# A change to a kernel

A Trainium2 kernel in raw Bass. Each change is traced through the code before it is run; then its result is given, and at the end why.

## The inputs

From the reference program:

~~~python
kernel_name = 'mk_vit_tower_cls_d4_tok_img768_r4_d547cc'
~~~

The reference program's inputs, by name, type and shape:

~~~text
x: float32 [8, 3, 128, 128]
cls_tok: float32 [1, 1, 192]
L0_tok_w_patch: float32 [768, 192]
L0_tok_b_patch: float32 [192]
L0_tok_g1: float32 [192]
L0_tok_beta1: float32 [192]
L0_tok_w_qkv: float32 [192, 2304]
L0_tok_w_out: float32 [768, 192]
L0_tok_b_out: float32 [192]
L0_tok_g2: float32 [192]
L0_tok_beta2: float32 [192]
L0_tok_w_ff1: float32 [192, 768]
L0_tok_b_ff1: float32 [768]
L0_tok_w_ff2: float32 [768, 192]
L0_tok_b_ff2: float32 [192]
L0_attn_Wq: float32 [192, 768]
L0_attn_Wk: float32 [192, 768]
L0_attn_Wv: float32 [192, 384]
L0_attn_Wg: float32 [192, 384]
L0_attn_Wo: float32 [384, 192]
L0_attn_gn_weight: float32 [384]
L0_attn_gn_bias: float32 [384]
L0_ffn_router_w: float32 [16, 192]
L0_ffn_w1: float32 [192, 3072]
L0_ffn_w2: float32 [3072, 192]
L1_attn_W_Q: float32 [12, 192, 64]
L1_attn_b_Q: float32 [12, 64]
L1_attn_W_K: float32 [12, 192, 64]
L1_attn_b_K: float32 [12, 64]
L1_attn_W_V: float32 [12, 192, 64]
L1_attn_b_V: float32 [12, 64]
L1_attn_W_O: float32 [12, 64, 192]
L1_attn_b_O: float32 [192]
L1_ffn_router_w: float32 [192, 8]
L1_ffn_w1: float32 [8, 192, 768]
L1_ffn_w2: float32 [8, 768, 192]
L2_attn_w_qkv: float32 [576, 192]
L2_attn_b_qkv: float32 [576]
L2_attn_w_proj: float32 [192, 192]
L2_attn_b_proj: float32 [192]
L2_ffn_fc1_w: float32 [768, 192]
L2_ffn_fc1_b: float32 [768]
L2_ffn_fc2_w: float32 [192, 768]
L2_ffn_fc2_b: float32 [192]
L2_ffn_gate_pair: float32 [6, 2, 192]
L2_ffn_atom_in_w: float32 [5, 768, 192]
L2_ffn_atom_in_b: float32 [5, 768]
L2_ffn_atom_out_w: float32 [5, 192, 768]
L2_ffn_atom_out_b: float32 [5, 192]
L2_ffn_balance_bias: float32 [6, 2]
L3_attn_w_q: float32 [8, 192, 96]
L3_attn_w_k: float32 [8, 192, 96]
L3_attn_w_v: float32 [8, 192, 96]
L3_attn_w_o: float32 [8, 96, 192]
L3_attn_rel_emb: float32 [8, 199, 96, 1]
L3_ffn_slots: float32 [64, 192]
L3_ffn_scale: float32 [64]
L3_ffn_fc1_weight: float32 [64, 192, 768]
L3_ffn_fc1_bias: float32 [64, 768]
L3_ffn_fc2_weight: float32 [64, 768, 192]
L3_ffn_fc2_bias: float32 [64, 192]
L3_ffn_norm_weight: float32 [192]
~~~

## The kernel

This version passes the check below. Parts that the changes do not touch are left out, as marked.

~~~python
from contextlib import ExitStack
import numpy as np
import concourse.bass as bass
from concourse import mybir
F32 = mybir.dt.float32
BF16 = mybir.dt.bfloat16
I32 = mybir.dt.int32
ALU = mybir.AluOpType
ACT = mybir.ActivationFunctionType
AX = mybir.AxisListType
B = 8
PATCHES = 64
T = PATCHES + 1
N = B * T
HALF = N // 2
D = 192
KC, KP = 2, 96
MLP = 768
HC = MLP // 128
SLOTS = 64
# ... lines 21 to 24 left out
ENTRY_TOK = 0
ENTRY_MOE0 = 1
ENTRY_MOE1 = ENTRY_MOE0 + 4
# ... lines 28 to 34 stand in the diff
    b_patch=2, cls=2, g1=2, beta1=2, g2=2, beta2=2, tok_b_out=2, tok_b_ff1=6, tok_b_ff2=2,
    gn_w=3, gn_b=3, router0=KC * E0, b_q=6, b_k=6, b_o=2, router1=KC * E1,
    b_qkv=9, b_proj=2, fc1_b=6, fc2_b=2, gate_pair=KC * 2 * NCLS, balance=2 * NCLS,
    atom_in_b=ATOMS * HC, atom_out_b=2 * KC * NCLS,
    norm_w=2, slots=D, slot_scale=1, slot_b1=SLOTS * HC, slot_b2=KC * SLOTS,
)
PACKS = dict(
    tok=dict(w_patch=6 * D, wq=KC * 768, wk=KC * 768, wv=KC * 768, wo=6 * D),
    ret=dict(wq=KC * 768, wk=KC * 768, wv=KC * 384, wg=KC * 384, wo=3 * D,
             cos_q=T, sin_q=T, cos_k=T, sin_k=T, mask=6 * T, perm=128),
    rope=dict(wq=KC * 768, wk=KC * 768, wv=KC * 768, wo=6 * D, b_v=768,
              cos=T, sin=T, causal=T, perm=128),
    quant=dict(w_qkv=9 * D, w_proj=KC * 384),
    rel=dict(wq=KC * 768, wk=KC * 768, wv=KC * 768, wo=8 * D, emb=12 * 96, flip=T),
)
def offsets(fields):
    at, out = 0, {}
# ... lines 52 to 55 left out
LAST = 99
class Signal:
    def __init__(self, sem):
        self.sem, self.base, self.total = sem, 0, 0
    def take(self, total):
        part = Signal(self.sem)
        part.base, part.total = self.base, total
        self.base += total
        return part
    def at(self, n):
        assert 1 <= n <= self.total, (n, self.total)
        return self.sem, self.base + n
class Order:
    def __init__(self, sem):
        self.sem, self.n = sem, 0
    def settle(self, eng, ins):
        self.n += 1
        ins.then_inc(self.sem, 1)
        eng.wait_ge(self.sem, self.n)
class Env:
# ... lines 76 to 81 stand in the diff
        ap = ap.unsqueeze(1)
    return ap.to_broadcast(list(shape))
def norm_stage(e, gamma=None, beta=None, center=True):
    h, xc, sq, xn, std = e.h, e.xc, e.sq, e.xn, e.std
    h_ready = e.h_ready
# ... lines 87 to 90 left out
    def tensor(pe):
        for r in h_ready:
# ... lines 93 to 120 left out
    def scalar(act):
        act.wait_ge(*xc_ready.at(1))
        act.activation(sq[:, :, :], xc[:, :, :], ACT.Square).then_inc(sq_ready.sem, 1)
        act.wait_ge(*var_ps.at(1))
        act.activation(halves(std[:, :]), e.ps[0:KP, 2:4, 0:HALF], ACT.Sqrt, bias=e.eps[0:KP, :],
                       scale=1.0 / D).then_inc(std_ready.sem, 1)
    e.add(tensor=tensor, vector=vector, scalar=scalar)
def project_stage(e, units, ready, pack=None):
# ... lines 129 to 135 left out
        for i, (rows, parts, _, _) in enumerate(units):
# ... lines 137 to 143 left out
    def scalar(act):
        for i in range(0, n, 2):
            rows, _, dst, bias = units[i]
            act.wait_ge(*ps_ready.at(i + 1))
            act.activation(halves(dst), e.ps[0:rows, 2 * (i % 4):2 * (i % 4) + 2, 0:HALF], ACT.Identity,
                           bias=0.0 if bias is None else bias).then_inc(by_act.sem, 1)
    def vector(dve):
        for i in range(1, n, 2):
            rows, _, dst, bias = units[i]
# ... lines 153 to 156 left out
            else:
                dve.tensor_scalar(halves(dst), src, bias, None, ALU.add).then_inc(by_dve.sem, 1)
    e.add(tensor=tensor, scalar=scalar, vector=vector)
def rotate_stage(e, units, perm, ready):
# ... lines 161 to 188 left out
    def scalar(act):
        for i in range(n):
# ... lines 191 to 194 left out
            bias = units[i][1]
            act.activation(halves(x[:, i % 2, :]), e.ps[:, 2 * (i % 2):2 * (i % 2) + 2, 0:HALF], ACT.Identity,
                           bias=0.0 if bias is None else bias).then_inc(x_sb.sem, 1)
# ... lines 198 to 218 left out
    e.add(tensor=tensor, scalar=scalar, gpsimd=gpsimd, vector=vector)
def attention_stage(e, kind, wv, ready, q_of, k_of, heads, dv, scale, t0=0, b_v=None, causal=None, bias=None,
# ... lines 221 to 251 left out
    def tensor(pe):
# ... lines 253 to 282 left out
        def outputs(b):
# ... lines 284 to 287 left out
            for i in range(hh):
                for par in range(2):
                    h = 2 * i + par
                    rows = slice(64 * par, 64 * par + 64) if paired else slice(0, dv)
# ... lines 292 to 302 left out
    def scalar(act):
        def values(b):
# ... lines 305 to 309 left out
            if b_v is None:
                act.activation(dst, src, ACT.Copy).then_inc(v_sb.sem, 1)
# ... lines 312 to 407 left out
    e.add(tensor=tensor, scalar=scalar, gpsimd=gpsimd, vector=vector)
def out_stage(e, parts, ready, bias=None):
# ... lines 410 to 427 left out
    e.add(tensor=tensor, vector=vector)
    e.h_ready = [added.at(1)]
def ffn_stage(e, first, entries, func, bias=None, out_bias=None, expert_of=None, ready=(), add=None):
    n = entries * HC
    up_ps, acted = e.sig["ffn_up"].take(n), e.sig["ffn_act"].take(n)
    gated = e.sig["ffn_gated"].take(n) if expert_of else None
    down, added = e.sig["ffn_down"].take(n), e.sig["h_ready"].take(1)
# ... lines 435 to 439 left out
    def tensor(pe):
# ... lines 441 to 443 left out
        def up(c):
            entry = first + c // HC
            if c % HC == 0:
                pe.wait_ge(e.up_loaded[entry % RING], 16 * (entry // RING + 1))
            if c >= 2:
                pe.wait_ge(*acted.at(c - 1))
            w = e.w_up[:, entry % RING, :].rearrange("p (k n) -> p k n", k=KC)
            for u in range(2):
                for k in range(KC):
                    last = pe.matmul(e.ps[:, 2 * (c % 2) + u, 0:HALF], w[:, k, 128 * (c % HC):128 * (c % HC) + 128],
                                     halves(e.xn[:, k, :])[:, u, :], start=(k == 0), stop=(k == KC - 1))
            last.then_inc(up_ps.sem, 1)
        def dn(c):
            entry = first + c // HC
            if c % HC == 0:
                pe.wait_ge(e.down_loaded[entry % RING], 16 * (entry // RING + 1))
            pe.wait_ge(*hidden_ready.at(c + 1))
            w = e.w_down[:, entry % RING, :].rearrange("p (c n) -> p c n", c=HC)
            for j in range(KC):
                for u in range(2):
                    last = pe.matmul(e.ps[0:KP, 4 + 2 * j + u, 0:HALF], w[:, c % HC, KP * j:KP * j + KP],
                                     halves(e.hid[:, c % 3, :])[:, u, :], start=(c == 0), stop=(c == n - 1))
            last.then_inc(down.sem, 1)
# ... lines 467 to 471 left out
    def scalar(act):
        for c in range(n):
            act.wait_ge(*up_ps.at(c + 1))
            if c >= 3:
                act.wait_ge(*down.at(c - 2))
            act.activation(halves(e.hid[:, c % 3, :]), e.ps[:, 2 * (c % 2):2 * (c % 2) + 2, 0:HALF], func,
                           bias=0.0 if bias is None else bias[:, c:c + 1]).then_inc(acted.sem, 1)
    def vector(dve):
        if expert_of:
            for c in range(n):
                dve.wait_ge(*acted.at(c + 1))
                dve.tensor_tensor(e.hid[:, c % 3, :], e.hid[:, c % 3, :], e.gates[:, expert_of(c), :], ALU.mult)\
                   .then_inc(gated.sem, 1)
        dve.wait_ge(*down.at(n))
# ... lines 486 to 494 left out
    e.add(tensor=tensor, scalar=scalar, vector=vector)
    e.h_ready = [added.at(1)]
# ... lines 497 to 548 left out
    e.add(tensor=tensor, scalar=scalar, vector=vector)
def build(nc, a, scratch, out):
    e = Env()
    e.scratch = scratch
    with ExitStack() as ctx:
        def sb(name, shape, dt=F32):
            return ctx.enter_context(nc.sbuf_tensor(name, shape, dt))
        def sem(name):
            return ctx.enter_context(nc.semaphore(name))
        res_at, res_n = offsets(RESIDENT)
        pack_at = {k: offsets(v) for k, v in PACKS.items()}
        res = sb("resident_sb", [128, res_n])
        pack_buf = [sb("pack_a", [128, max(pack_at[k][1] for k in ("tok", "rope", "rel"))]),
                    sb("pack_b", [128, max(pack_at[k][1] for k in ("ret", "quant"))])]
        def field(name, rows=128):
            at, n = res_at[name]
            return res[0:rows, at:at + n]
        def packed(stage, name, rows=128):
            at, n = pack_at[stage][0][name]
# ... lines 568 to 575 stand in the diff
        e.qT, e.kT, e.oT = big
        e.big = big
        work = sb("work", [128, 4680])
        e.work = work
        def part(at, rows, shape):
            n = 1
            for s in shape:
                n *= s
            names = " ".join(f"d{i}" for i in range(len(shape)))
            return work[0:rows, at:at + n].rearrange(f"p ({names}) -> p {names}",
                                                     **{f"d{i}": s for i, s in enumerate(shape)})
        e.part = part
        e.z = part(0, T, [2, 2, 390])
        e.pt = part(1560, T, [2, 2, 390])
        e.vb = part(3120, T, [2, 768])
# ... lines 591 to 595 left out
        e.mx, e.rs = sb("row_max", [T, 2, 6]), sb("row_sum", [T, 2, 2, 6])
        e.rt_p, e.rt_left = sb("rt_p", [T, B, E0]), sb("rt_left", [T, B, E0])
        e.rt_m8, e.rt_sum = sb("rt_m8", [T, B, 8]), sb("rt_sum", [T, B])
        e.eps = sb("eps", [128, 1])
        e.qs, e.qs2, e.qi = sb("q_scalars", [128, 64]), sb("q_scalars2", [128, 8]), sb("q_int", [128, 1], I32)[:, :]
        e.mx12, e.fi = sb("q_rows", [T, 2, 4, PADC]), sb("q_rows_int", [T, 4, PADC], I32)
        e.v16 = sb("q_values", [T, 768], BF16)
        e.emb_sum = sb("emb_sum", [86, 12])
        e.ps = ctx.enter_context(nc.psum_tensor("ps", [128, 8, 512], F32))
        names = """mean_ps xc_ready sq_ready var_ps std_ready xn_ready proj_ps proj_by_act proj_by_dve
            rot_ps rot_x rot_swapped rot_cosed rot_sined rot_turned
            att_v_ps att_v_sb att_s_ps att_s_read att_z att_p att_r att_pn att_pt_ps att_pt_sb att_o_ps att_o_sb
            att_fill out_ps h_ready ffn_up ffn_act ffn_gated ffn_down
            rt_ps rt_z rt_p rt_g rt_rep_ps rt_rep_sb""".split() + EXTRA_SIGNALS
        e.sig = {n: Signal(sem(n)) for n in names}
# ... lines 611 to 616 stand in the diff
        e.down_loaded = [sem(f"down_loaded{i}") for i in range(RING)]
        e.up_used, e.down_used = [], []
        progs = dict(tensor=[], vector=[], scalar=[], gpsimd=[], sync=[])
        def add(**k):
            for name, f in k.items():
                progs[name].append(f)
        e.add = add
        e.a = a
        e.nc = nc
        e.sem = sem
        e.sb = sb
        stages = ALL_STAGES[:LAST]
        def first_scalar(act):
            act.dma_start(pack_buf[1][:, 0:pack_at["ret"][1]], a["pack_ret"]).then_inc(e.pack_loaded[1], 16)
# ... lines 631 to 638 left out
        add(scalar=first_scalar, vector=first_vector, tensor=first_tensor, gpsimd=first_gpsimd)
        e.pack_uses = [1, 1]
        e.pack_buf, e.pack_at = pack_buf, pack_at
        e.h_ready = None
        for s in stages:
            s(e)
        h_ready = e.h_ready
        block = ctx.enter_context(nc.Block())
        @block.sync
        def _(sp):
# ... lines 649 to 655 stand in the diff
                if i >= RING:
                    sp.wait_ge(*e.down_used[i - RING])
                sp.dma_start(e.w_down[:, i % RING, :], a["ffn_down"][i]).then_inc(e.down_loaded[i % RING], 16)
            for f in progs["sync"]:
                f(sp)
            for r in h_ready:
                sp.wait_ge(*r)
            for slot in range(2):
                sp.wait_ge(e.pack_loaded[slot], 16 * e.pack_uses[slot])
            sp.dma_start(out, e.h[:, :, :]).then_inc(e.out_stored, 16)
            sp.wait_ge(e.out_stored, 16)
# ... lines 667 to 690 left out
    e.add(scalar=scalar)
def kc(ap, width):
    return lambda k, lo=0, hi=width: ap[:, k * width + lo:k * width + hi]
# ... lines 694 to 706 left out
    e.h_ready = e.projected
# ... lines 708 to 724 left out
    def add(dve, added):
        for j in range(KC):
            last = dve.scalar_tensor_tensor(
                out=halves(e.h[:, j, :]), in0=e.ps[0:KP, 4 + 2 * j:6 + 2 * j, 0:HALF],
                scalar=e.field("tok_b_ff2")[0:KP, j:j + 1], in1=halves(e.h[:, j, :]), op0=ALU.add, op1=ALU.add)
        e.dve_order.settle(dve, last)
        hv = e.h[:, :, :].rearrange("p k (b t) -> p k b t", t=T)
        dve.tensor_copy(hv[:, :, :, 0], e.field("cls", KP).unsqueeze(2).to_broadcast([KP, KC, B]))\
           .then_inc(added.sem, 1)
# ... lines 734 to 794 left out
    e.add(tensor=tensor, scalar=scalar, vector=vector)
# ... lines 796 to 829 left out
    ffn_stage(e, ENTRY_MOE1, E1, ACT.Gelu, expert_of=lambda c: c // HC, ready=[e.gated])
# ... lines 831 to 833 left out
def stage_quant(e):
# ... lines 835 to 838 left out
    at = [e.pack_at["quant"][1]]
    def ints(rows, n):
        lo = at[0]
# ... lines 842 to 858 left out
    s_att, negx0, x15, invx0, tmpi, half = col1(53), col1(54), col1(55), col1(56), col1(57), col1(58)
    pre, s_ctx, ratio_c = col1(59), col1(60), col1(61)
# ... lines 861 to 867 left out
    def w_vector(dve):
# ... lines 869 to 887 left out
        dve.tensor_copy(wpT, ps16(3)[:, 0:PADC * D]).then_inc(wT_sb.sem, 1)
# ... lines 889 to 906 left out
    e.add(vector=w_vector, tensor=w_tensor)
    norm_stage(e)
    x_ready = e.xn_ready
    def peak_gpsimd(i):
        def gpsimd(pool):
            pool.wait_ge(*peak.at(i))
            pool.partition_all_reduce(red, mx1, 128, bass.bass_isa.ReduceOp.max).then_inc(peaked.sem, 1)
        return gpsimd
    def x_vector(dve):
# ... lines 916 to 923 left out
        round16(dve, x_int.rearrange("p (k n) -> p k n", k=KC), e.xc[:, :, :]).then_inc(xint_ready.sem, 1)
# ... lines 925 to 928 left out
        dve.tensor_copy(half, s_x).then_inc(bint_ready.sem, 1)
    bint_ready = e.sig["q_bint"].take(1)
    e.add(vector=x_vector, gpsimd=peak_gpsimd(1))
# ... lines 932 to 961 left out
    e.add(vector=r_vector, gpsimd=peak_gpsimd(2))
# ... lines 963 to 1013 left out
    def scalar(act):
        act.wait_ge(*q16_ready.at(1))
        for b in range(B):
# ... lines 1017 to 1022 left out
            act.activation(r_, r_, ACT.Identity, bias=negx0[0:T, :], scale=0.5).then_inc(sg["v"].sem, 1)
# ... lines 1024 to 1079 left out
    e.add(tensor=tensor, scalar=scalar, gpsimd=gpsimd, vector=vector)
    c16_ready = e.sig["q_c16"].take(1)
    def c_vector(dve):
# ... lines 1083 to 1097 left out
        for j in range(KC):
            last = dve.tensor_scalar(halves(e.xc[:, j, :]), e.ps[0:KP, 2 * j:2 * j + 2, 0:HALF],
                                     bint_p[:, j:j + 1], out_s[:, j:j + 1], ALU.add, ALU.mult)
        dve_do(dve, last)
        dve.tensor_tensor(e.h[:, :, :], e.h[:, :, :], e.xc[:, :, :], ALU.add).then_inc(added.sem, 1)
    out_ps, added = e.sig["out_ps"].take(1), e.sig["h_ready"].take(1)
    def c_tensor(pe):
# ... lines 1105 to 1107 left out
                for c in range(PADC):
                    last = pe.matmul(e.ps[0:KP, 2 * j + u, 0:HALF], wpT[:, KP * (KC * c + j):KP * (KC * c + j) + KP],
                                     ctx16[:, c, u * HALF:(u + 1) * HALF], start=(c == 0), stop=(c == PADC - 1))
# ... lines 1111 to 1116 stand in the diff
    R = 2
    do = lambda dve, ins: e.dve_order.settle(dve, ins)
    cl = e.part(1600, KP, [KC, NCLS, B])
    prod = e.part(1700, KP, [KC, R, NCLS, B])
    c2 = e.part(1900, KP, [KC, NC_TOK])
    gw = e.field("gate_pair", KP).rearrange("p (k r n) -> p k r n", k=KC, r=R)
    gw2 = e.part(2000, KP, [KC, R * NCLS])
    lens = e.part(2030, 128, [NC_TOK + R * NCLS])
    lg = e.part(2100, 128, [R, NCLS, B])
    m = e.part(2200, 128, [NCLS, B])
    gate = e.part(2300, 128, [R, NCLS, B])
    H = [e.part(2400 + 288 * r, 128, [HC, NCLS, B]) for r in range(R)]
    pre = [e.part(3000 + 288 * i, 128, [HC, NCLS, B]) for i in range(2)]
    res = [e.part(3600 + 96 * r, KP, [KC, NCLS, B]) for r in range(R)]
# ... lines 1131 to 1136 left out
        for src, lo, n in ((prod.rearrange("p k r n b -> p k (r n b)"), 0, 96), (c2, 96, 48), (gw2, 144, 12)):
# ... lines 1138 to 1165 left out
        both = lambda ap: ap.unsqueeze(1).to_broadcast([128, R, NCLS, B])
# ... lines 1167 to 1174 left out
    e.add(tensor=g_tensor, scalar=g_scalar, vector=g_vector)
# ... lines 1176 to 1184 left out
    up, pre_ready, acted = e.sig["a_up"].take(ATOMS), e.sig["a_pre"].take(ATOMS), e.sig["a_act"].take(ATOMS)
    down, added = e.sig["a_down"].take(ATOMS), e.sig["h_ready"].take(1)
# ... lines 1187 to 1190 left out
    def tensor(pe):
        for a in range(ATOMS):
            entry = ENTRY_ATOM + a
            pe.wait_ge(e.up_loaded[entry % RING], 16 * (entry // RING + 1))
# ... lines 1195 to 1201 left out
            last.then_inc(up.sem, 1)
        pe.wait_ge(*acted.at(ATOMS))
        for a in range(ATOMS):
            entry = ENTRY_ATOM + a
            pe.wait_ge(e.down_loaded[entry % RING], 16 * (entry // RING + 1))
# ... lines 1207 to 1213 left out
            last.then_inc(down.sem, 1)
    def scalar(act):
        for a in range(ATOMS):
            act.wait_ge(*pre_ready.at(a + 1))
            route = 0 if a < 3 else 1
            act.activation(H[route][:, :, classes(a), :], pre[a % 2][:, :, classes(a), :], ACT.Gelu)\
               .then_inc(acted.sem, 1)
    def vector(dve):
        bias = e.field("atom_in_b").rearrange("p (a c) -> p a c", a=ATOMS)
        for a in range(ATOMS):
            dve.wait_ge(*up.at(a + 1))
            if a >= 2:
                dve.wait_ge(*acted.at(a - 1))
# ... lines 1227 to 1230 left out
        dve.wait_ge(*down.at(ATOMS))
# ... lines 1232 to 1239 left out
    e.add(tensor=tensor, scalar=scalar, vector=vector)
    e.h_ready = [added.at(1)]
def stage_rel_attn(e):
# ... lines 1243 to 1246 left out
    bias = e.zf[0:T, :, 0:4 * T]
# ... lines 1248 to 1258 left out
    def b_scalar(act):
# ... lines 1260 to 1264 left out
        act.dma_start(hankel, bass.AP(e.scratch.tensor, 0, [[1, T], [W, 8], [1, T]])).then_inc(e.hankel_loaded, 16)
# ... lines 1266 to 1272 left out
    e.add(vector=b_vector, scalar=b_scalar, tensor=b_tensor)
# ... lines 1274 to 1278 left out
    attention_stage(e, "biased", lambda k, g: wv(k, 384 * g, 384 * g + 384), e.projected,
                    attn_qk(e.qT, 96), attn_qk(e.kT, 96), 8, 96, 96 ** -0.5, bias=bias)
    wo = e.packed("rel", "wo", 96).rearrange("p (h n) -> p h n", h=8)
    out_stage(e, [((lambda j, c=c: wo[:, c, KP * j:KP * j + KP]), (lambda u, c=c: halves(e.oT[0:96, c, :])[:, u, :]))
                  for c in range(8)], [e.attended])
def stage_slots(e):
    norm_stage(e)
# ... lines 1286 to 1292 stand in the diff
    dispT = e.big[1][0:T, 2, 0:S * B].rearrange("p (b s) -> p b s", b=B)
    combT = e.big[1][0:S, 3, :].rearrange("p (b t) -> p b t", b=B)
    xrow = e.big[1][0:T, 4:7, :].rearrange("p c n -> p (c n)")[:, 0:B * D]
    yrow = e.big[2][0:S, 0:3, :].rearrange("p c n -> p (c n)")[:, 0:B * D]
# ... lines 1297 to 1303 stand in the diff
    def ones_sum(pe, src, bank):
        for u in range(2):
            for k in range(KC):
# ... lines 1307 to 1309 left out
    def tensor(pe):
        pe.wait_ge(*s["slr"].at(1))
        for k in range(KC):
            last = pe.transpose(e.ps[0:KP, 7, k * S:k * S + S], sl[:, k * KP:(k + 1) * KP], e.ident[0:S, 0:S])
# ... lines 1314 to 1319 left out
        for b in range(B):
            for k in range(KC):
                last = pe.transpose(e.ps[0:T, 4 + b // 2, (b % 2) * D + k * KP:(b % 2) * D + k * KP + KP],
                                    xr[:, k, b * T:b * T + T], e.ident[0:KP, 0:KP])
        pe.wait_ge(*s["tok"].at(1))
        for u in range(2):
            for k in range(KC):
                pe.matmul(e.ps[0:S, u, 0:HALF], slT[:, k, :], halves(tok[:, k, :])[:, u, :],
                          start=(k == 0), stop=(k == KC - 1))
        for b in range(B):
            for k in range(KC):
                last = pe.matmul(e.ps[0:T, 2, b * S:b * S + S], tok[:, k, b * T:b * T + T], slT[:, k, :],
# ... lines 1332 to 1334 left out
        for b in range(B):
            pe.transpose(e.ps[0:T, 3, b * S:b * S + S], disp[:, b, :], e.ident[0:S, 0:S])
        for b in range(B):
# ... lines 1338 to 1346 stand in the diff
        act.wait_ge(*s["sl2"].at(1))
        act.activation(sn[:, 1:2], sn[:, 0:1], ACT.Sqrt).then_inc(s["sln"].sem, 1)
        act.wait_ge(*x_ready)
        act.activation(e.sq[:, :, :], e.xn[:, :, :], ACT.Square).then_inc(s["ms_sq"].sem, 1)
        act.wait_ge(*s["ms_ps"].at(1))
        act.activation(halves(e.std[:, :]), e.ps[0:KP, 0:2, 0:HALF], ACT.Sqrt, bias=e.eps[0:KP, :], scale=1.0 / D)\
# ... lines 1353 to 1360 left out
    def vector(dve):
# ... lines 1362 to 1382 left out
        dve.tensor_tensor(tok, xr, e.std[:, :].unsqueeze(1).to_broadcast([KP, KC, N]), ALU.mult).then_inc(s["tok"].sem, 1)
# ... lines 1384 to 1389 left out
        dve.tensor_tensor(disp.rearrange("p (u b) t -> p u b t", u=2), lgd,
                          md.rearrange("p (u b) -> p u b", u=2).unsqueeze(3).to_broadcast([S, 2, B // 2, T]),
                          ALU.subtract)
        dve.tensor_tensor(comb, lgc, mc.unsqueeze(2).to_broadcast([T, B, S]), ALU.subtract).then_inc(s["z"].sem, 1)
        dve.tensor_copy(xrow.rearrange("p (q n) -> p q n", q=4), e.ps[0:T, 4:8, 0:2 * D])
# ... lines 1395 to 1399 left out
        dve.tensor_tensor(disp, disp, sd.unsqueeze(2).to_broadcast([S, B, T]), ALU.mult)
        dve.tensor_tensor(comb, comb, sc.unsqueeze(2).to_broadcast([T, B, S]), ALU.mult).then_inc(s["w"].sem, 1)
        dve.wait_ge(*s["t_ps"].at(1))
# ... lines 1403 to 1508 stand in the diff
                                    y2[:, k, :, b], e.ident[0:KP, 0:KP])
        last.then_inc(turned.sem, 1)
        pe.wait_ge(*rows_sb.at(1))
        for j in range(KC):
            for b in range(B):
                last = pe.matmul(e.ps[0:KP, 4 + 2 * j + b // 4, (b % 4) * T:(b % 4) * T + T],
                                 yrow[:, b * D + j * KP:b * D + j * KP + KP], combT[:, b, :], start=True, stop=True)
        last.then_inc(out_ps.sem, 1)
    def o_vector(dve):
        dve.wait_ge(*turned.at(1))
        dve.tensor_copy(yrow.rearrange("p (q n) -> p q n", q=4), e.ps[0:S, 0:4, 0:2 * D]).then_inc(rows_sb.sem, 1)
        dve.wait_ge(*out_ps.at(1))
        for j in range(KC):
            last = dve.tensor_tensor(halves(e.h[:, j, :]), e.ps[0:KP, 4 + 2 * j:6 + 2 * j, 0:HALF],
                                     halves(e.h[:, j, :]), ALU.add)
# ... lines 1524 to 1537 stand in the diff
    at, n = offsets(fields)
    out = np.zeros((128, n), np.float32)
    for name, v in values.items():
        lo, width = at[name]
        v = v.reshape(v.shape[0], -1)
        assert v.shape[1] == width, (name, v.shape, width)
        out[0:v.shape[0], lo:lo + width] = v
    assert set(values) == set(fields), set(fields) ^ set(values)
    return out
def constant_tables():
    f = np.float32
    pos = np.arange(T, dtype=f)
    half = 64
    inv = f(1.0) / f(10000.0) ** (np.arange(half, dtype=f) / f(half))
# ... lines 1552 to 1574 left out
def host_layout(i):
    i = {k: np.asarray(v) for k, v in i.items()}
    c = constant_tables()
    def rows(w, p=KP):
# ... lines 1579 to 1593 left out
    a["resident"] = pack_fields(RESIDENT, dict(
        ones=np.ones((128, 128)), ident=np.eye(128), group_ones=c["group_ones"],
        b_patch=col(i["L0_tok_b_patch"], KP), cls=col(i["cls_tok"].reshape(-1), KP),
# ... lines 1597 to 1600 left out
        router0=rows(i["L0_ffn_router_w"].T), b_q=col(i["L1_attn_b_Q"][:, rope].reshape(-1), 128),
        b_k=col(i["L1_attn_b_K"][:, rope].reshape(-1), 128), b_o=col(i["L1_attn_b_O"], KP),
        router1=rows(i["L1_ffn_router_w"]), b_qkv=col(padded_b.reshape(-1), 128),
        b_proj=col(i["L2_attn_b_proj"], KP), fc1_b=col(i["L2_ffn_fc1_b"], 128), fc2_b=col(i["L2_ffn_fc2_b"], KP),
        gate_pair=i["L2_ffn_gate_pair"].reshape(NCLS, 2, KC, KP).transpose(3, 2, 1, 0),
        balance=np.broadcast_to(i["L2_ffn_balance_bias"].T.reshape(1, 2 * NCLS), (128, 2 * NCLS)),
# ... lines 1607 to 1613 stand in the diff
        w_patch=rows(i["L0_tok_w_patch"], 128), wq=rows(wqkv[:, 0:768]), wk=rows(wqkv[:, 768:1536]),
        wv=rows(wqkv[:, 1536:]), wo=rows(i["L0_tok_w_out"], 128)))
    a["pack_ret"] = pack_fields(PACKS["ret"], dict(
        wq=rows(i["L0_attn_Wq"]), wk=rows(i["L0_attn_Wk"]), wv=rows(i["L0_attn_Wv"]), wg=rows(i["L0_attn_Wg"]),
        wo=rows(i["L0_attn_Wo"], 128), cos_q=c["cos_q"], sin_q=c["sin_q"], cos_k=c["cos_k"], sin_k=c["sin_k"],
        mask=c["mask"], perm=c["swap64"]))
    a["pack_rope"] = pack_fields(PACKS["rope"], dict(
        wq=rows(heads(i["L1_attn_W_Q"][:, :, rope])), wk=rows(heads(i["L1_attn_W_K"][:, :, rope])),
        wv=rows(heads(i["L1_attn_W_V"])), wo=rows(i["L1_attn_W_O"].reshape(768, D), 128),
        b_v=np.broadcast_to(i["L1_attn_b_V"].reshape(1, 768), (T, 768)), cos=c["cos"], sin=c["sin"],
        causal=c["causal"], perm=c["swap32"]))
    a["pack_quant"] = pack_fields(PACKS["quant"], dict(
        w_qkv=rows(padded.reshape(9 * 128, D), 128), w_proj=rows(padded_p.reshape(D, 384))))
    a["pack_rel"] = pack_fields(PACKS["rel"], dict(
        wq=rows(heads(i["L3_attn_w_q"])), wk=rows(heads(i["L3_attn_w_k"])), wv=rows(heads(i["L3_attn_w_v"])),
        wo=i["L3_attn_w_o"].transpose(1, 0, 2), emb=emb, flip=np.eye(T)[::-1]))
    x = i["x"].reshape(B, 3, 8, 16, 8, 16).transpose(3, 5, 1, 0, 2, 4).reshape(768, B, PATCHES)
    full = np.zeros((768, B, T), np.float32)
# ... lines 1632 to 1642 stand in the diff
    from concourse.bass_utils import run_bass_kernel_spmd
    arrays = host_layout(inputs)
    nc = bacc.Bacc("TRN2", target_bir_lowering=False, num_devices=1)
# ... lines 1646 to 1651 left out
    return np.ascontiguousarray(got.transpose(2, 1, 0).reshape(B, T, D))
~~~

## The check

Each version is built for the chip and then run in the instruction-level simulator with its race detector on. The run must end, and the outputs must be finite and agree with the reference within bounds. A version can fail by a data race, a semaphore race, a deadlock, NaN or inf, wrong values, a read of memory that it has not written, or a refusal by the build. The simulator fills memory that was never written with NaN and refuses most reads of bytes that still belong to an earlier tile. The race detector takes semaphore waits and drains, with what follows from them, as order. Queue order serves between TensorE's matmuls and transposes, except in the row-tile case below; on another engine it does not order a compute instruction's write after an earlier compute instruction's read, whatever the distance. It also counts as data races, when nothing orders them, two engines on one PSUM bank and 32-partition quadrant, reads included; two matmuls from different row tiles of one tiling mode into one bank and quadrant; and two Pool instructions in which different Q7 cores both read or both write the same 16 partitions, the cores being counted from each operand's start partition. A wait on an engine's compute instruction covers its earlier compute instructions. Most reads of SBUF or PSUM bytes last written under another tensor's name are refused, padding included.

## Change 1, to the kernel above

~~~diff
--- before.py
+++ after.py
@@ -28,7 +28,8 @@
 ENTRY_FC = ENTRY_MOE1 + E1
 ENTRY_ATOM = ENTRY_FC + 1
 ENTRY_SLOT = ENTRY_ATOM + ATOMS
-ENTRIES = ENTRY_SLOT + SLOTS
+ENTRIES = ENTRY_SLOT
+UNIT = 3 * MLP
 RING = 4
 RESIDENT = dict(
     ones=128, ident=128, group_ones=128,
@@ -76,6 +77,8 @@
     pass
 def halves(ap):
     return ap.rearrange("p (u n) -> p u n", u=2)
+def strided(ap, offset, *dims):
+    return bass.AP(ap.tensor, ap.offset + offset, [list(ap.ap[0])] + [list(d) for d in dims])
 def over_images(table, shape):
     ap = table
     for _ in shape[1:-1]:
@@ -568,8 +571,12 @@
             return pack_buf[("tok", "ret", "rope", "quant", "rel").index(stage) % 2][0:rows, at:at + n]
         e.field, e.packed = field, packed
         e.ones, e.ident = field("ones"), field("ident")
-        e.w_up = sb("w_up", [KP, RING, KC * MLP])
+        w_up = sb("w_up", [128, RING, KC * MLP])
+        e.w_up = w_up[0:KP, :, :]
         e.w_down = sb("w_down", [128, RING, HC * D])
+        flat = [w_up[:, :, :].rearrange("p r n -> p (r n)"), e.w_down[:, :, :].rearrange("p r n -> p (r n)"),
+                pack_buf[1], pack_buf[0]]
+        e.slot_places = [f[:, UNIT * p:UNIT * p + UNIT] for f in flat for p in range(2)]
         e.h, e.xn, e.xc, e.sq = (sb(n, [KP, KC, N]) for n in ("h", "xn", "xc", "sq"))
         e.std = sb("std", [KP, N])
         big = [sb(n, [128, 8, N]) for n in ("q_or_gates", "k_or_gates", "o_or_patches")]
@@ -611,6 +618,7 @@
         e.dve_order, e.act_order, e.pool_order = Order(sem("dve_order")), Order(sem("act_order")), Order(sem("pool_order"))
         e.res_loaded, e.out_stored = sem("res_loaded"), sem("out_stored")
         e.x_loaded = sem("x_loaded")
+        e.slot_zeroed, e.slot_loaded = sem("slot_zeroed"), [sem(f"slot_loaded{n}") for n in range(8)]
         e.scratch_written, e.hankel_loaded = sem("scratch_written"), sem("hankel_loaded")
         e.pack_loaded = [sem("pack_a_loaded"), sem("pack_b_loaded")]
         e.up_loaded = [sem(f"up_loaded{i}") for i in range(RING)]
@@ -649,7 +657,7 @@
             sp.dma_start(res[:, :], a["resident"]).then_inc(e.res_loaded, 16)
             sp.dma_start(e.oT[:, 0:6, :], a["patches"]).then_inc(e.x_loaded, 16)
             sp.dma_start(pack_buf[0][:, 0:pack_at["tok"][1]], a["pack_tok"]).then_inc(e.pack_loaded[0], 16)
-            for i in range(min(len(e.up_used) + (RING if SLOT_STAGES else 0), ENTRIES)):
+            for i in range(len(e.up_used)):
                 if i >= RING:
                     sp.wait_ge(*e.up_used[i - RING])
                 sp.dma_start(e.w_up[:, i % RING, :], a["ffn_up"][i]).then_inc(e.up_loaded[i % RING], 16)
@@ -1111,6 +1119,7 @@
         last.then_inc(out_ps.sem, 1)
     e.add(vector=c_vector, gpsimd=peak_gpsimd(3), tensor=c_tensor)
     e.h_ready = [added.at(1)]
+    e.pack_b_free = e.h_ready
 def stage_routes(e):
     norm_stage(e)
     x_ready = e.xn_ready
@@ -1286,7 +1295,7 @@
     do = lambda dve, ins: e.dve_order.settle(dve, ins)
     S = SLOTS
     xr, tok = e.big[0][0:KP, 0:2, :], e.big[0][0:KP, 2:4, :]
-    yT = e.big[0][0:KP, 4:6, 0:S * B].rearrange("p k (s b) -> p k s b", b=B)
+    ytop, ybot = e.big[0][:, 4, 0:S * B], e.big[0][:, 5, 0:S * B // 2]
     y2 = e.big[0][0:KP, 6:8, 0:S * B].rearrange("p k (s b) -> p k s b", b=B)
     disp = e.big[1][0:S, 0, :].rearrange("p (b t) -> p b t", b=B)
     comb = e.big[1][0:T, 1, 0:S * B].rearrange("p (b s) -> p b s", b=B)
@@ -1297,7 +1306,6 @@
     sl, sl2, slT = e.part(0, S, [D]), e.part(192, S, [D]), e.part(384, KP, [KC, S])
     sn = e.part(520, S, [2])
     mb, sb_ = e.part(530, T, [2, B]), e.part(550, T, [2, B])
-    hb, hg = e.part(600, 128, [2, HC, B]), e.part(700, 128, [2, HC, B])
     names = "sl2 sln slr slt_ps slt_sb ms_sq ms_ps ms_std xr l_sq l_ps l_n tok lg_ps z p w t_ps t_sb y_ps y_sb".split()
     s = {n: e.sig["so_" + n].take(1) for n in names}
     x_ready = e.xn_ready
@@ -1338,9 +1346,9 @@
             last = pe.transpose(e.ps[0:S, b // 4, (b % 4) * T:(b % 4) * T + T], comb[:, b, :], e.ident[0:T, 0:T])
         last.then_inc(s["t_ps"].sem, 1)
         pe.wait_ge(*s["t_sb"].at(1))
-        for k in range(KC):
+        for lo, m in ((0, 128), (128, 64)):
             for b in range(B):
-                last = pe.matmul(e.ps[0:KP, 4 + k, b * S:b * S + S], xrow[:, b * D + k * KP:b * D + k * KP + KP],
+                last = pe.matmul(e.ps[0:m, 4 + lo // 128, b * S:b * S + S], xrow[:, b * D + lo:b * D + lo + m],
                                  dispT[:, b, :], start=True, stop=True)
         last.then_inc(s["y_ps"].sem, 1)
     def scalar(act):
@@ -1403,106 +1411,179 @@
         dve.tensor_copy(combT.rearrange("p (u b) t -> p u b t", u=2), e.ps[0:S, 0:2, 0:HALF].rearrange("p u (b t) -> p u b t", t=T))
         dve.tensor_copy(dispT, e.ps[0:T, 3, 0:S * B].rearrange("p (b s) -> p b s", b=B)).then_inc(s["t_sb"].sem, 1)
         dve.wait_ge(*s["y_ps"].at(1))
-        for k in range(KC):
-            last = dve.tensor_copy(yT[:, k], e.ps[0:KP, 4 + k, 0:S * B].rearrange("p (b s) -> p s b", b=B))
+        dve.tensor_copy(ytop.rearrange("p (s b) -> p s b", b=B), e.ps[:, 4, 0:S * B].rearrange("p (b s) -> p s b", b=B))
+        for half in range(2):
+            last = dve.tensor_copy(ybot[64 * half:64 * half + 64].rearrange("p (s b) -> p s b", b=B),
+                                   e.ps[0:64, 5, 0:S * B].rearrange("p (b s o) -> p o s b", b=B, o=2)[:, half])
         last.then_inc(s["y_sb"].sem, 1)
     e.add(tensor=tensor, scalar=scalar, vector=vector)
-    up, pre, acted = e.sig["sl_up"], e.sig["sl_pre"], e.sig["sl_act"]
-    down, out = e.sig["sl_down"], e.sig["sl_out"]
-    place = lambda u: (ENTRY_SLOT + u) % RING
-    loads = lambda u: (ENTRY_SLOT + u) // RING
-    GROUPS = SLOTS // RING
-    b1 = e.field("slot_b1").rearrange("p (s c) -> p s c", c=HC)
+    GS = 4
+    GR = GS * B
+    GROUPS = S // GS
+    sig = {n: e.sig["sl_" + n] for n in "stat up h turn1 pre act down y turn2 out".split()}
+    place = e.slot_places
+    b1 = e.field("slot_b1").rearrange("p (c s) -> p c s", c=HC)
     b2 = e.field("slot_b2", KP).rearrange("p (k s) -> p k s", k=KC)
-    def grouped(eng, body, last_body=None):
-        body(0)
-        with eng.Fori(1, GROUPS - 1) as i:
-            body(i)
-        (last_body or body)(GROUPS - 1)
-    def looped(i):
-        return not isinstance(i, int)
+    stat = e.part(600, 128, [2, 6, GR])
+    gel = e.part(1000, 128, [2, GS, HC, GR])
+    preb = e.part(2600, 128, [2, HC * GR])
+    hrow = e.part(3000, GR, [2, MLP])
+    yo = e.xc[0:GR, 0, 0:2 * D].rearrange("p (t n) -> p t n", t=2)
+    freed = list(e.h_ready)
+    def turns(eng, body):
+        body(0, False)
+        with eng.Fori(1, GROUPS // 2 - 1) as i:
+            body(i, False)
+        body(GROUPS // 2 - 1, True)
+    def since(eng, signal, n):
+        if not isinstance(n, int) or n > 0:
+            eng.wait_ge(signal.sem, n)
+    def slot_gpsimd(pool):
+        for r in freed:
+            pool.wait_ge(*r)
+        pool.memset(stat, 0.0)
+        pool.memset(gel, 0.0).then_inc(e.slot_zeroed, 1)
+        pool.wait_ge(e.slot_zeroed, 1)
+        pool.wait_ge(*s["y_sb"].at(1))
+        def body(i, final):
+            for v in range(2):
+                g = 2 * i + v
+                since(pool, sig["up"], 2 * g - 2)
+                f = stat[:, v].rearrange("p m r -> p (m r)")
+                pool.tensor_copy(strided(f, 0, [40, GS], [1, B]), ytop[:, bass.ds(g * GR, GR)].rearrange("p (u b) -> p u b", b=B))\
+                    .then_inc(sig["stat"].sem, 1)
+                for half in range(2):
+                    rows = slice(64 * half, 64 * half + 64)
+                    pool.wait_ge(sig["stat"].sem, 3 * g + half + 1)
+                    pool.tensor_copy(strided(f[rows], GS * GR + half * B, [48, 2], [1, B]),
+                                     ybot[rows, bass.ds(g * 2 * B, 2 * B)].rearrange("p (u b) -> p u b", b=B))\
+                        .then_inc(sig["stat"].sem, 1)
+                pool.wait_ge(sig["stat"].sem, 3 * g + 3)
+        turns(pool, body)
     def slot_tensor(pe):
-        pe.wait_ge(*s["y_sb"].at(1))
-        def do_up(i, u):
-            if looped(i) or RING * i + u >= 2:
-                pe.wait_ge(pre.sem, RING * i + u - 1)
-            p = place(u)
-            pe.wait_ge(e.up_loaded[p], 16 * (i + loads(u) + 1))
-            w = e.w_up[:, p, :].rearrange("p (k n) -> p k n", k=KC)
-            y = e.big[0][0:KP, 4:6, bass.ds((RING * i + u) * B, B)]
+        def up(i, v, p):
+            g = 2 * i + v
+            if p == 0:
+                pe.wait_ge(sig["stat"].sem, 3 * g + 3)
+                since(pe, sig["h"], g - 1)
+            pe.wait_ge(e.slot_loaded[4 * v + p], 16 * (i + 1))
+            w = place[4 * v + p].rearrange("p (m n) -> p m n", m=3)
+            for m, part in enumerate((2 * p, 2 * p + 1, GS + p)):
+                for n in range(2):
+                    last = pe.matmul(e.ps[0:GR, 2 * v + n, 0:384], stat[:, v, part, :], w[:, m, 384 * n:384 * n + 384],
+                                     start=(p == 0 and m == 0), stop=(p == 1 and m == 2))
+            last.then_inc(sig["up"].sem, 1)
+        def turn1(i, v):
+            g = 2 * i + v
+            pe.wait_ge(sig["h"].sem, g + 1)
+            since(pe, sig["pre"], g)
             for c in range(HC):
-                for k in range(KC):
-                    last = pe.matmul(e.ps[:, u % 2, B * c:B * c + B], w[:, k, 128 * c:128 * c + 128], y[:, k, :],
-                                     start=(k == 0), stop=(k == KC - 1))
-            last.then_inc(up.sem, 1)
-        def do_down(i, u):
-            p = place(u)
-            pe.wait_ge(e.down_loaded[p], 16 * (i + loads(u) + 1))
-            pe.wait_ge(acted.sem, RING * i + u + 1)
-            if looped(i) or RING * i + u >= 2:
-                pe.wait_ge(out.sem, RING * i + u - 1)
-            w = e.w_down[:, p, :].rearrange("p (c n) -> p c n", c=HC)
-            for j in range(KC):
-                for c in range(HC):
-                    last = pe.matmul(e.ps[0:KP, 2 + u % 2, B * j:B * j + B], w[:, c, KP * j:KP * j + KP],
-                                     hg[:, u % 2, c, :], start=(c == 0), stop=(c == HC - 1))
-            last.then_inc(down.sem, 1)
-        def body(i, final=False):
-            for u in range(RING):
-                if u + 1 < RING:
-                    do_up(i, u + 1)
-                elif not final:
-                    do_up(i + 1, 0)
-                do_down(i, u)
-        do_up(0, 0)
-        grouped(pe, body, lambda i: body(i, True))
+                last = pe.matmul(e.ps[:, 4, GR * c:GR * c + GR], hrow[:, v, 128 * c:128 * c + 128],
+                                 e.ident[0:GR, 0:GR], start=True, stop=True)
+            last.then_inc(sig["turn1"].sem, 1)
+        def dn(i, v):
+            g = 2 * i + v
+            pe.wait_ge(sig["act"].sem, g + 1)
+            since(pe, sig["y"], g - 1)
+            for p in range(2):
+                pe.wait_ge(e.slot_loaded[4 * v + 2 + p], 16 * (i + 1))
+                w = place[4 * v + 2 + p].rearrange("p (u c n) -> p u c n", u=2, c=HC)
+                for u in range(2):
+                    for c in range(HC):
+                        last = pe.matmul(e.ps[0:GR, 5 + v, 0:D], gel[:, v, 2 * p + u, c, :], w[:, u, c, :],
+                                         start=(p == 0 and u == 0 and c == 0), stop=(p == 1 and u == 1 and c == HC - 1))
+                last.then_inc(sig["down"].sem, 1)
+        def turn2(i, v):
+            g = 2 * i + v
+            pe.wait_ge(sig["y"].sem, g + 1)
+            since(pe, sig["out"], g)
+            for k in range(KC):
+                last = pe.matmul(e.ps[0:KP, 7, GR * k:GR * k + GR], yo[:, v, KP * k:KP * k + KP],
+                                 e.ident[0:GR, 0:GR], start=True, stop=True)
+            last.then_inc(sig["turn2"].sem, 1)
+        def body(i, final):
+            for v in range(2):
+                nxt = (i, 1) if v == 0 else (i + 1, 0)
+                more = v == 0 or not final
+                if more:
+                    up(*nxt, 0)
+                turn1(i, v)
+                if v == 1:
+                    turn2(i, 0)
+                elif not isinstance(i, int) or i != 0:
+                    turn2(i - 1, 1)
+                if more:
+                    up(*nxt, 1)
+                dn(i, v)
+        up(0, 0, 0)
+        up(0, 0, 1)
+        turns(pe, body)
+        turn2(GROUPS // 2 - 1, 1)
     def slot_scalar(act):
-        def body(i):
-            for u in range(RING):
-                act.wait_ge(pre.sem, RING * i + u + 1)
-                if looped(i) or RING * i + u >= 2:
-                    act.wait_ge(down.sem, RING * i + u - 1)
-                act.activation(hg[:, u % 2], hb[:, u % 2], ACT.Gelu).then_inc(acted.sem, 1)
-        grouped(act, body)
+        def body(i, final):
+            for v in range(2):
+                g = 2 * i + v
+                act.wait_ge(sig["up"].sem, 2 * g + 2)
+                since(act, sig["turn1"], g - 1)
+                act.activation(hrow[:, v].rearrange("p (n m) -> p n m", n=2), e.ps[0:GR, 2 * v:2 * v + 2, 0:384],
+                               ACT.Copy).then_inc(sig["h"].sem, 1)
+                act.wait_ge(sig["pre"].sem, g + 1)
+                since(act, sig["down"], 2 * g - 2)
+                out = strided(gel[:, v].rearrange("p u c r -> p (u c r)"), 0, [GR, HC], [HC * GR + B, GS], [1, B])
+                act.activation(out, preb[:, v].rearrange("p (c u b) -> p c u b", c=HC, u=GS), ACT.Gelu)\
+                   .then_inc(sig["act"].sem, 1)
+        act.wait_ge(e.slot_zeroed, 1)
+        turns(act, body)
     def slot_vector(dve):
-        def do_pre(i, u):
-            dve.wait_ge(up.sem, RING * i + u + 1)
-            if looped(i) or RING * i + u >= 2:
-                dve.wait_ge(acted.sem, RING * i + u - 1)
-            bias = b1[:, bass.ds(RING * i + u, 1), :].rearrange("p s c -> p (s c)").unsqueeze(2)
-            dve.tensor_tensor(hb[:, u % 2], e.ps[:, u % 2, 0:HC * B].rearrange("p (c b) -> p c b", b=B),
-                              bias.to_broadcast([128, HC, B]), ALU.add).then_inc(pre.sem, 1)
-        def do_out(i, u):
-            dve.wait_ge(down.sem, RING * i + u + 1)
-            bias = b2[:, :, bass.ds(RING * i + u, 1)]
-            dve.tensor_tensor(e.big[0][0:KP, 6:8, bass.ds((RING * i + u) * B, B)],
-                              e.ps[0:KP, 2 + u % 2, 0:KC * B].rearrange("p (k b) -> p k b", b=B),
-                              bias.to_broadcast([KP, KC, B]), ALU.add).then_inc(out.sem, 1)
-        def body(i, final=False):
-            for u in range(RING):
-                if u + 1 < RING:
-                    do_pre(i, u + 1)
-                elif not final:
-                    do_pre(i + 1, 0)
-                do_out(i, u)
-        do_pre(0, 0)
-        grouped(dve, body, lambda i: body(i, True))
+        def out(i, v):
+            g = 2 * i + v
+            dve.wait_ge(sig["turn2"].sem, g + 1)
+            bias = b2[:, :, bass.ds(g * GS, GS)].unsqueeze(3).to_broadcast([KP, KC, GS, B])
+            dve.tensor_tensor(e.big[0][0:KP, 6:8, bass.ds(g * GR, GR)].rearrange("p k (u b) -> p k u b", b=B),
+                              e.ps[0:KP, 7, 0:KC * GR].rearrange("p (k u b) -> p k u b", k=KC, b=B), bias, ALU.add)\
+               .then_inc(sig["out"].sem, 1)
+        def body(i, final):
+            for v in range(2):
+                g = 2 * i + v
+                dve.wait_ge(sig["turn1"].sem, g + 1)
+                since(dve, sig["act"], g - 1)
+                bias = b1[:, :, bass.ds(g * GS, GS)].unsqueeze(3).to_broadcast([128, HC, GS, B])
+                dve.tensor_tensor(preb[:, v].rearrange("p (c u b) -> p c u b", c=HC, u=GS),
+                                  e.ps[:, 4, 0:HC * GR].rearrange("p (c u b) -> p c u b", c=HC, u=GS), bias, ALU.add)\
+                   .then_inc(sig["pre"].sem, 1)
+                if v == 1:
+                    out(i, 0)
+                elif not isinstance(i, int) or i != 0:
+                    out(i - 1, 1)
+                dve.wait_ge(sig["down"].sem, 2 * g + 2)
+                since(dve, sig["turn2"], g - 1)
+                dve.tensor_copy(yo[:, v, :], e.ps[0:GR, 5 + v, 0:D]).then_inc(sig["y"].sem, 1)
+        turns(dve, body)
+        out(GROUPS // 2 - 1, 1)
     def slot_sync(sp):
-        def body(i):
-            for u in range(RING):
-                p = place(u)
-                sp.wait_ge(up.sem, RING * i + u + 1)
-                sp.dma_start(e.w_up[:, p, :], e.a["ffn_up"][ENTRY_SLOT + RING * (i + 1) + u]).then_inc(e.up_loaded[p], 16)
-                sp.wait_ge(down.sem, RING * i + u + 1)
-                sp.dma_start(e.w_down[:, p, :], e.a["ffn_down"][ENTRY_SLOT + RING * (i + 1) + u])\
-                  .then_inc(e.down_loaded[p], 16)
-        with sp.Fori(0, GROUPS - 1) as i:
-            body(i)
-    e.add(tensor=slot_tensor, scalar=slot_scalar, vector=slot_vector, sync=slot_sync)
+        for n in range(2 * GS):
+            if n == 0:
+                sp.wait_ge(*e.up_used[-1])
+            if n == 2:
+                sp.wait_ge(*e.down_used[-1])
+            if n == 4:
+                for r in e.pack_b_free:
+                    sp.wait_ge(*r)
+            if n == 6:
+                for r in freed:
+                    sp.wait_ge(*r)
+            sp.dma_start(place[n], e.a["slot_w"][n]).then_inc(e.slot_loaded[n], 16)
+        with sp.Fori(0, GROUPS // 2 - 1) as i:
+            for v in range(2):
+                for p in range(4):
+                    n = 4 * v + p
+                    sp.wait_ge(sig["up" if p < 2 else "down"].sem, 2 * (2 * i + v) + p % 2 + 1)
+                    sp.dma_start(place[n], e.a["slot_w"][8 * (i + 1) + n]).then_inc(e.slot_loaded[n], 16)
+    e.add(gpsimd=slot_gpsimd, tensor=slot_tensor, scalar=slot_scalar, vector=slot_vector, sync=slot_sync)
     turned, rows_sb = e.sig["so_yr_ps"].take(1), e.sig["so_yr_sb"].take(1)
     out_ps, added = e.sig["out_ps"].take(1), e.sig["h_ready"].take(1)
     def o_tensor(pe):
-        pe.wait_ge(out.sem, SLOTS)
+        pe.wait_ge(e.sig["sl_out"].sem, GROUPS)
         for b in range(B):
             for k in range(KC):
                 last = pe.transpose(e.ps[0:S, b // 2, (b % 2) * D + k * KP:(b % 2) * D + k * KP + KP],
@@ -1524,14 +1605,13 @@
         last.then_inc(added.sem, 1)
     e.add(tensor=o_tensor, vector=o_vector)
     e.h_ready = [added.at(1)]
-SLOT_STAGES = LAST >= 11
 EXTRA_SIGNALS = """gn_sums gn_ps gn_sq gn_silu gn_cent gn_std gn_done
     q_wint q_wt_ps q_wt_sb q_peak q_peaked q_xint q_bint q_q16 q_c16
     q_s_ps q_x q_f2 q_q q_pw q_r q_v q_e16 q_eT_ps q_eT_sb q_v_ps q_v_sb q_o_ps q_o_sb
     g_sq g_dots g_lens g_z g_p a_up a_pre a_act a_down rb_sum rb_flip rb_sb
     so_sl2 so_sln so_slr so_slt_ps so_slt_sb so_ms_sq so_ms_ps so_ms_std so_xr so_l_sq so_l_ps so_l_n so_tok
     so_lg_ps so_z so_p so_w so_t_ps so_t_sb so_y_ps so_y_sb so_yr_ps so_yr_sb
-    sl_up sl_pre sl_act sl_down sl_out""".split()
+    sl_stat sl_up sl_h sl_turn1 sl_pre sl_act sl_down sl_y sl_turn2 sl_out""".split()
 ALL_STAGES = [stage_embed, stage_tok_attn, stage_tok_ffn, stage_retention, stage_moe0, stage_rope_attn, stage_moe1,
               stage_quant, stage_routes, stage_rel_attn, stage_slots]
 def pack_fields(fields, values):
@@ -1607,7 +1687,7 @@
         atom_in_b=i["L2_ffn_atom_in_b"].reshape(ATOMS, HC, 128).transpose(2, 0, 1),
         atom_out_b=i["L2_ffn_atom_out_b"][dst].reshape(NCLS, 2, KC, KP).transpose(3, 1, 2, 0),
         norm_w=col(i["L3_ffn_norm_weight"], KP), slots=i["L3_ffn_slots"], slot_scale=i["L3_ffn_scale"][:, None],
-        slot_b1=i["L3_ffn_fc1_bias"].reshape(SLOTS, HC, 128).transpose(2, 0, 1),
+        slot_b1=i["L3_ffn_fc1_bias"].reshape(SLOTS, HC, 128).transpose(2, 1, 0),
         slot_b2=i["L3_ffn_fc2_bias"].reshape(SLOTS, KC, KP).transpose(2, 1, 0)))
     wqkv = i["L0_tok_w_qkv"]
     a["pack_tok"] = pack_fields(PACKS["tok"], dict(
@@ -1632,11 +1712,17 @@
     full[:, :, 1:] = x
     a["patches"] = np.ascontiguousarray(rows(full.reshape(768, N), 128))
     ups = [i["L0_tok_w_ff1"]] + [i["L0_ffn_w1"][:, 768 * n:768 * n + 768] for n in range(4)] + list(i["L1_ffn_w1"]) + \
-        [i["L2_ffn_fc1_w"].T] + [w.T for w in i["L2_ffn_atom_in_w"]] + list(i["L3_ffn_fc1_weight"])
+        [i["L2_ffn_fc1_w"].T] + [w.T for w in i["L2_ffn_atom_in_w"]]
     downs = [i["L0_tok_w_ff2"]] + [i["L0_ffn_w2"][768 * n:768 * n + 768] for n in range(4)] + list(i["L1_ffn_w2"]) + \
-        [i["L2_ffn_fc2_w"].T] + [w.T for w in i["L2_ffn_atom_out_w"]] + list(i["L3_ffn_fc2_weight"])
+        [i["L2_ffn_fc2_w"].T] + [w.T for w in i["L2_ffn_atom_out_w"]]
     a["ffn_up"] = np.stack([rows(w).reshape(KP, KC * MLP) for w in ups])
     a["ffn_down"] = np.stack([rows(w, 128).reshape(128, HC * D) for w in downs])
+    w1 = i["L3_ffn_fc1_weight"].reshape(SLOTS // 2, 2, D, MLP)
+    top = w1[:, :, 0:128].transpose(0, 2, 1, 3).reshape(SLOTS // 2, 128, 2 * MLP)
+    up = np.concatenate([top, w1[:, :, 128:].reshape(SLOTS // 2, 128, MLP)], axis=2)
+    down = i["L3_ffn_fc2_weight"].reshape(SLOTS // 2, 2, HC, 128, D).transpose(0, 3, 1, 2, 4)
+    a["slot_w"] = np.stack([up.reshape(-1, 2, 128, UNIT), down.reshape(-1, 2, 128, UNIT)], axis=1)\
+        .reshape(-1, 128, UNIT)
     return {k: np.ascontiguousarray(v) for k, v in a.items()}
 def kernel(**inputs):
     import concourse.bacc as bacc
~~~

### Trace

1. Hunks in order.
   - Constants: ENTRIES drops the slots; UNIT = 2304.
   - `strided` is a hand-built AP helper.
   - w_up grows to 128 rows; eight `slot_places` over w_up, w_down, pack_b, pack_a.
   - New semaphores `slot_zeroed` and eight `slot_loaded`.
   - The sync preload covers only used entries.
   - `pack_b_free` is taken at the end of quant.
   - yT becomes ytop/ybot (big[0] chunks 4, 5); hb/hg go.
   - y matmuls are split 128+64 into banks 4, 5.
   - The slot loop is rewritten for groups of 4 slots: work columns 600..4536, xc, banks 0-7, `sl_*` signals.
   - o_tensor waits for GROUPS.
   - Host: slot_b1 order and the `slot_w` array.

2. Places. w_up holds 4*1536 = 6144 columns and w_down 4*1152 = 4608. pack_b needs 4608, and ret has 1536*2+768*2 = 4608 before its wo. pack_a holds wq, wk, wv of rel, 4608 already. Two units are 4608, so all fit. v=0 takes w_up (up) and w_down (down); v=1 takes pack_b and pack_a.

3. Who still reads those buffers at the first load? n=0 waits `e.up_used[-1]`, n=2 waits `e.down_used[-1]`; PE order puts earlier entries before the last one. n=4 waits quant's last add, after `c_tensor` has read wpT. n=6 waits `freed`, the rel stage's add, which follows PE's last read of wo. `freed` is taken from `e.h_ready`, which the printed lines of norm_stage only read. The lines that append to up_used are left out.

4. Host weights. `up` per pair is 128 rows by [slot 2p top, slot 2p+1 top, bottoms], the bottom row being 64*half+d. `down` per pair is (128, 2, HC, D) = 2304 columns. The stack gives index 4g + {up0, up1, down0, down1}; sync loads `8 * (i + 1) + n` with n = 4v+p, which is 4g+p for g = 2(i+1)+v. The last trip, i=6, v=1, p=3, reads index 63.

5. ytop/ybot. Matmul output column b*64+slot. For ybot, "(b s o)" with o=2 gives slot 2s+o, and `[:, half]` puts odd slots at partitions 64-127. Both are fully written: ytop 128x512, ybot both halves x256. The three DVE copies precede y_sb, whose increment sits on the last and covers the others. The input starts at partition 0 and the output at 64 in one half; VectorE's two-SBUF-input rule concerns inputs only, and this input is a single one in PSUM.

6. stat block layout. Part u, column 8u+b is flat 32u+8u = 40u: `[40, GS]` agrees. Bottom part 4+p, column 8(2p+half), is flat 128+48p+8half: `GS * GR + half * B` and `[48, 2]` agree. PE uses parts (2p, 2p+1, 4+p) against m=0,1,2. Other columns are zero from the memset, so row 8u+b receives only slot u.

7. gel: slot u, chunk c, column 8u+b is 192u+32c+8u+b; the strides [32,6], [200,4], [1,8] are right, and the input order (c,u,b) is the same. Zeros elsewhere stay, since each v writes the same positions every time.

8. Work columns: stat 600-984, gel 1000-2536, preb 2600-2984, hrow 3000-4536, below 4680. sl, slT, sn, mb end before 600. Could the memset clobber rel attention's z/pt/vb? Pool first waits `freed`, behind attention's chain. ACT waits `slot_zeroed`, so gel is zeroed before its write; Pool itself waits it before its copies.

9. Pool order. Copy 1 starts at partition 0, copies 2 and 3 at 0 and 64, so different cores may touch the same partitions. Waits 3g+1, 3g+2 and 3g+3 separate every neighbour. Reuse of stat[v] for g=2 waits up ≥ 2, that is both halves of group 0; g=15 waits 28, groups 0-13. That is the reader at g-2.

10. PSUM. up uses banks 2v, 2v+1; p=0 opens and p=1,m=2 closes. Between them turn1 (bank 4) and turn2 (bank 7) use other banks, so `first_mm`'s bank-wide clearing, as the Trainium skill's PSUM page states it, harms no open sum. Within bank 4 each chunk is one complete matmul, with data kept. dn uses bank 5+v, its sum unbroken. Row tiles: the K=32 matmuls all start at row 0.

11. PSUM reuse: up(g) waits h ≥ g-1 (ACT read g-2 done); turn1(g) waits pre ≥ g; dn(g) waits y ≥ g-1; turn2(g) waits out ≥ g. Each counts the last reader of that bank. First use: stat ≥ 3 follows y_sb, which follows DVE's reads of banks 0, 1, 3, 4, 5.

12. SBUF reuse: hrow[v] waits turn1 ≥ g-1; preb waits act ≥ g-1; gel waits down ≥ 2g-2; yo waits turn2 ≥ g-1. All name group g-2's reader. yo lies in xc; Square's read of xc and DVE's own earlier reads are behind the norm signals from which the slot chain descends.

13. Is there a cycle? First trips on PE: up(0), up(1,p0), turn1(0) [h 1], up(1,p1), dn(0) [act 1]. ACT: h(0), act(0), h(1). DVE: pre(0), y(0) at down 2, pre(1). PE then runs up(2,p0): stat 9, h ≥ 1, slot_loaded[0] ≥ 32. Sync reloads place 0 at up ≥ 1, independent of this step. turn1(1) needs h 2, from up=4, done. turn2(0) needs y 1, done; DVE then gives out(0). up(2,p1) needs place 1, reloaded at up ≥ 2. dn(1) needs act 2.

14. Middle trip i=3 (g=6,7): sync serves place 4 after place 3, whose wait down ≥ 14 is dn(6), issued before up(9). Place 0 of the next sync trip follows place 7's down ≥ 16, from dn(7), and is needed only by up(10), later. Last: body(7, True) skips up(16), dn(15) runs, turn2(15) follows, and DVE's out(15) brings out to 16. Sync ends at i=6, so its counts are all met.

15. slot_loaded: one DMA in flight per semaphore, because the reload waits for PE's use, which follows PE's wait at 16*(i+1). No wait can be met by another increment.

16. turn shapes: hrow[0:32,128 columns] with a 32x32 identity gives [128,32]; yo[0:32,96] gives [96,32]. b1 as (128, HC, S) suits the transposed slot_b1; y2 column s*8+b is what o_tensor reads. Elementwise operands have three free dims. The memset of gel has four, contiguous, which the four step/count pairs hold. Semaphores total about 140, below the 256 on the core, of which some are reserved. GpSimd touches SBUF only.

17. Weighing: no fault was found. The riskiest new access is the Pool writing stat beneath PE, closed by `since(pool, sig["up"], 2 * g - 2)`; next is the load into packs, closed by `pack_b_free` and `freed`. Residual doubt lies in left-out lines and in builder limits for dynamic access patterns. The forecast is that the version passes.

Verdict before the run: it passes the check (chance of passing: 83 in 100).

### Result

The version passed the check.

## Why change 1 passed

A near version failed with a data race:

~~~text
RaceCondition: Serialization hazard (Pool instruction with Q7 core 4 reading SBUF partitions 64-79 then Pool instruction with Q7 core 0 reading SBUF partitions 64-79): the earlier instruction is Pool instruction #87 and engine Pool is only synchronized with Pool instructions through #86 when the current instruction issues; two Q7 cores both reading, or both writing, the same 16 SBUF partitions at the same time can corrupt data and hang the Pool engine (seen on trn2 hardware). Make the Pool engine wait for the earlier instruction's completion before it issues the current one.
Earlier instruction:
[cut]
~~~

From that version to this one:

~~~diff
--- before.py
+++ after.py
@@ -1451,10 +1451,13 @@
                 since(pool, sig["up"], 2 * g - 2)
                 f = stat[:, v].rearrange("p m r -> p (m r)")
-                pool.tensor_copy(strided(f, 0, [40, GS], [1, B]), ytop[:, bass.ds(g * GR, GR)].rearrange("p (u b) -> p u b", b=B))
+                pool.tensor_copy(strided(f, 0, [40, GS], [1, B]), ytop[:, bass.ds(g * GR, GR)].rearrange("p (u b) -> p u b", b=B))\
+                    .then_inc(sig["stat"].sem, 1)
                 for half in range(2):
                     rows = slice(64 * half, 64 * half + 64)
-                    last = pool.tensor_copy(strided(f[rows], GS * GR + half * B, [48, 2], [1, B]),
-                                            ybot[rows, bass.ds(g * 2 * B, 2 * B)].rearrange("p (u b) -> p u b", b=B))
-                last.then_inc(sig["stat"].sem, 1)
+                    pool.wait_ge(sig["stat"].sem, 3 * g + half + 1)
+                    pool.tensor_copy(strided(f[rows], GS * GR + half * B, [48, 2], [1, B]),
+                                     ybot[rows, bass.ds(g * 2 * B, 2 * B)].rearrange("p (u b) -> p u b", b=B))\
+                        .then_inc(sig["stat"].sem, 1)
+                pool.wait_ge(sig["stat"].sem, 3 * g + 3)
         turns(pool, body)
     def slot_tensor(pe):
@@ -1462,5 +1465,5 @@
             g = 2 * i + v
             if p == 0:
-                pe.wait_ge(sig["stat"].sem, g + 1)
+                pe.wait_ge(sig["stat"].sem, 3 * g + 3)
                 since(pe, sig["h"], g - 1)
             pe.wait_ge(e.slot_loaded[4 * v + p], 16 * (i + 1))
~~~

The easiest place to break is the Pool's three copies per group. The first, from `ytop[:, ...]`, starts at partition 0 and spans 128 partitions, so core 4 serves partitions 64-79. The copy with half 1 starts at partition 64, and since cores are counted from the operand's start, core 0 serves 64-79. Unordered, two cores touch the same 16 partitions.

In this version each copy increments `sig["stat"]`, and `pool.wait_ge(sig["stat"].sem, 3 * g + half + 1)` stands before each half copy: before half 1 it is 3g+2, so copies one and two are complete. `pool.wait_ge(sig["stat"].sem, 3 * g + 3)` holds back the next group's full-width copy, which would otherwise meet the half-1 copy from the other side.

The near version had neither wait and one increment per group. Its message names core 4, then core 0, both reading 64-79, with Pool synchronized only through #86 when #87 was the earlier instruction. That is the full-width copy followed by the half-1 copy: of the three copies only these two read partitions 64-79, the first by core 4 and the other by core 0. The rule comes from the message and the check's text; the GPSIMD page supports it in saying that consecutive Pool instructions are no barrier between cores. PE's wait became 3g+3 to match three increments.

The trace in hindsight. The forecast was right. Step 9 decided it: it named the start partitions 0 and 64 and the waits 3g+1, 3g+2, 3g+3 that separate every neighbour, which is what the near version lacked.

Step 2 holds in its pack_b sum: "1536*2+768*2 = 4608 before its wo" is right as 2·768·2 + 2·384·2 = 4608, so the step stands. 

Step 3 rested on left-out lines for `up_used` and for norm_stage's body; step 12 on the left-out norm signals; step 16's semaphore total agrees with the 142 that the printed lines create. The pass settles, for the simulator, the doubts about dynamic access patterns and left-out lines; the chip is not run.

To carry over. When a change puts Pool copies with different start partitions over the same partitions, count the Q7 cores from each operand's start and look for a completion wait between each such pair, including from the last copy of one trip to the first of the next.
